# A change to a kernel

A Trainium2 kernel in raw Bass. Each change is traced through the code before it is run; then its result is given, and at the end why.

## The inputs

From the reference program:

~~~python
kernel_name = 'mk_adaln_d1_jaxref_r8_47ba79'
~~~

The reference program's inputs, by name, type and shape:

~~~text
L0_attn_x: float32 [2, 1024, 128]
L0_attn_Wq: float32 [128, 1024]
L0_attn_Wk: float32 [128, 256]
L0_attn_Wv: float32 [128, 256]
L0_attn_Wo: float32 [1024, 128]
L0_ffn_wqkv: float32 [2, 128, 1536]
L0_ffn_q_scale: float32 [2, 64]
L0_ffn_k_scale: float32 [2, 64]
L0_ffn_wo: float32 [2, 512, 128]
L0_ffn_ln_g: float32 [2, 128]
L0_ffn_ln_b: float32 [2, 128]
L0_ffn_w1: float32 [2, 128, 682]
L0_ffn_b1: float32 [2, 682]
L0_ffn_w2: float32 [2, 341, 128]
L0_ffn_b2: float32 [2, 128]
L0_c: float32 [2, 128]
L0_wmod: float32 [128, 768]
~~~

## The kernel

This version passes the check below. Parts that the changes do not touch are left out, as marked.

~~~python
import math
from contextlib import ExitStack
import concourse.bass as bass
import numpy as np
from concourse import mybir
F32 = mybir.dt.float32
F32R = mybir.dt.float32r
ALU = mybir.AluOpType
ACT = mybir.ActivationFunctionType
AX_X = mybir.AxisListType.X
P = 128
B, N, D = 2, 1024, 128
TB = N // P
T = B * TB
H, KV, HD = 16, 4, 64
PAIRS = H // 2
GROUP = H // KV
HEADS = B * H
QW, KW = H * HD, KV * HD
DEPTH, FH, WIN = 2, 8, 64
INNER = FH * HD
# ... lines 22 to 28 left out
def shape_constants():
    f = np.float32
    pos = np.arange(N, dtype=f)
    inv = (f(1.0) / f(10000.0) ** (np.arange(0, HD, 2, dtype=f) / f(HD))).astype(f)
    ang = (pos[:, None] * inv[None, :]).astype(f).astype(np.float64)
    cos, sin = np.cos(ang).astype(f), np.sin(ang).astype(f)
    rope = np.stack([np.concatenate([cos, cos], 1), np.concatenate([sin, -sin], 1)], 1)
    half = np.arange(0, HD, 2, dtype=f)
    base = ((half + f(0.4 * HD)) / f(1.4 * HD)).astype(f)
    power = ((pos - f(N // 2)) / f(WIN // 2)).astype(f)
    scale = np.power(base[None, :].astype(np.float64), power[:, None].astype(np.float64))
    xc, xs = [], []
    for s in (8.0 * scale, 1.0 / scale):
        xc.append(np.concatenate([cos * s, cos * s], 1))
        xs.append(np.concatenate([sin * s, -sin * s], 1))
    xpos = np.stack([np.concatenate(xc, 1), np.concatenate(xs, 1)], 1).astype(f)
    start = 2.0 ** (-2.0 ** (-(math.log2(H) - 3)))
    slopes = np.array([start * start ** i for i in range(H)])
    far = np.arange(N) - (N - 1)
    bias = slopes[None, :, None] * far.reshape(TB, P).T[:, None, :]
    i = (np.arange(P) % WIN)[:, None]
    j = np.arange(2 * WIN)[None, :]
    seen = (j <= i + WIN) & (j >= i)
    mask = np.zeros((P, TB, 2 * WIN), f)
    mask[:] = np.where(seen, 0.0, -1e30)[:, None, :]
    mask[:WIN, 0, :WIN] = -1e30
    first = np.ones((P, T), f)
    first[:, ::TB] = 0.0
    return {
        "ident": np.eye(P, dtype=f),
        "rope": rope.astype(f),
        "xpos": xpos,
        "far": far.astype(f)[None, :],
        "slope": np.tile(slopes.astype(f)[None, :], (P, B)),
        "keybias": np.tile(bias.astype(f), (1, B, 1)),
        "mask": mask,
        "notfirst": first,
    }
def need(eng, sem, count):
    if count > 0:
        eng.wait_ge(sem, count)
def over_tiles(stages, tiles=T):
    for step in range(tiles + max(lag for _, lag in stages)):
        for fn, lag in stages:
            if 0 <= step - lag < tiles:
                fn(step - lag, (step - lag) % 2)
def adaln_block(nc, x, wq, wk, wv, wo, f_wqkv, f_qs, f_ks, f_wo, f_lg, f_lb, f_w1, f_b1, f_w2, f_b2,
                c, wmod, ident_d, rope_d, xpos_d, far_d, slope_d, keybias_d, mask_d, notfirst_d, out):
    qa_d = nc.dram_tensor("qa_scratch", (B, H, P, TB, P), F32, kind="Internal").ap()
# ... lines 78 to 83 stand in the diff
            return lambda name, shape, dt=F32: ctx.enter_context(nc.sbuf_tensor(name, shape, dt))
        def sem(name):
            early_sems.append(nc.alloc_semaphore(name))
            return early_sems[-1]
        early_sems = []
        sb = sb_in(whole)
        psum = whole.enter_context(nc.psum_tensor("psum", [P, 8, 512], F32))
        def banks(a, n=1):
            return psum[:, a:a + n, :].rearrange("p b c -> p (b c)")
        X = sb("X", [P, T, D])
        XF = sb("XF", [P, T, D])
        ident = sb("ident", [P, P])
        rows = sb("rows", [P, B, 4, D])
        minus_half = sb("minus_half", [P, 2 * FH])
        cols = sb("cols", [P, B, 6])
        ga, sbr, cbr, gbr = range(4)
        wo_sb = sb("wo_sb", [P, PAIRS, D])
        fw_qkv = sb("fw_qkv", [P, DEPTH, 3 * INNER])
        fw_o = sb("fw_o", [P, DEPTH, FH // 2, D])
        fw_1 = sb("fw_1", [P, DEPTH, 2 * HID])
        fw_2 = sb("fw_2", [P, DEPTH, HC, D])
        fb_1 = sb("fb_1", [P, DEPTH, 2, HC])
        f_ln = sb("f_ln", [P, DEPTH, 2])
        loaded_late = sem("loaded_late")
        late_loads = []
        with ExitStack() as ph:
            sb = sb_in(ph)
            w_sb = sb("w_sb", [P, QW + 2 * KW])
            rope = sb("rope_sb", [P, TB, 2, HD])
            wmod_sb = sb("wmod_sb", [P, 6 * D])
            cT = sb("cT", [P, B])
            ec = sb("ec", [P, B])
            silu = sb("silu", [P, B])
            silu_wide = sb("silu_wide", [P, B, P])
            guard = sb("guard", [P, B, 2, 2, D])
            bn = sb("bn", [P, 2, 6])
            mv = sb("mv", [P, 2, 2])
            rstd = sb("rstd", [P, 2, 1])
            var_eps = sb("var_eps", [P, 2, 1])
            xn = sb("xn", [P, 2, D])
            hT = sb("hT", [P, 2, P])
            t1 = sb("t1", [P, H + KV, HD])
            t2 = sb("t2", [P, H + KV, HD])
            qk = sb("qk", [P, 2, H + KV, HD])
            qs_ = sb("q_split", [P, 2, H, P], F32R)
            ks_ = sb("k_split", [P, 2, 2, KV, P], F32R)
# ... lines 130 to 132 left out
            ones = sb("ones", [P, KV, 1])
# ... lines 134 to 164 left out
            with nc.Block() as block:
# ... lines 166 to 192 left out
                def _(pool):
                    def late(dst, src):
                        pool.dma_start(dst, src).then_inc(loaded_late, 16)
# ... lines 196 to 220 left out
                def _(act):
# ... lines 222 to 230 left out
                    def take_v(t, s):
                        need(act, qkv_done, t + 1)
                        need(act, v_out[s], 16 * (t // 2))
                        act.activation(v_sb[:, s, :], ps_v, ACT.Copy).then_inc(v_copied, 1)
                    def take_transposed(t, s):
                        need(act, t_out[s], 48 * (t // 2))
                        for g in range(NTR):
                            need(act, tr_done, NTR * t + g + 1)
                            act.activation(tT[:, s, 4 * g:4 * g + 4, :].rearrange("p h c -> p (h c)"),
                                           banks(4 + g % 3), ACT.Copy).then_inc(tr_copied, 1)
                    def high_parts(t, s):
                        need(act, rope_step, 4 * t + 4)
                        need(act, tr_done, NTR * (t - 1))
                        act.activation(qs_[:, s, :, 0:HD], qk[:, s, 0:H, :], ACT.Copy, scale=HD ** -0.5)\
                            .then_inc(high_done, 1)
                        for r in range(2):
                            act.activation(ks_[:, s, 0, :, r * HD:(r + 1) * HD], qk[:, s, H:, :], ACT.Copy)\
# ... lines 248 to 250 left out
                def _(dve):
# ... lines 252 to 255 left out
                    dve.reciprocal(ec[:, :], ec[:, :]).then_inc(silu_step, 1)
                    dve.wait_ge(silu_step, 2)
                    dve.tensor_tensor(silu[:, :], cT[:, :], ec[:, :], ALU.mult).then_inc(silu_step, 1)
# ... lines 259 to 262 left out
                    dve.memset(ones[:, :, :], 1.0).then_inc(const_step, 1)
                    dve.wait_ge(const_step, 2)
                    for s in range(2):
                        dve.tensor_copy(ks_[:, s, 1, :, HD:HD + 1], ones[:, :, :]).then_inc(const_step, 1)
# ... lines 267 to 271 left out
                    for b in range(B):
# ... lines 273 to 275 left out
                        dve.tensor_scalar(guard[:, b, 0, :, :], gates, 0.0, 2.0, ALU.is_ge, ALU.mult)\
# ... lines 277 to 279 left out
                        dve.scalar_tensor_tensor(guard[:, b, 1, :, :], gates, -1.0, guard[:, b, 1, :, :],
                                                 ALU.mult, ALU.max).then_inc(const_step, 1)
                        dve.wait_ge(const_step, 9 + 3 * b)
                        dve.scalar_tensor_tensor(rows[:, b, 0:4:3, :], guard[:, b, 0, :, :], -1.0,
                                                 guard[:, b, 1, :, :], ALU.add, ALU.mult).then_inc(mod_step, 1)
                        dve.tensor_copy(rows[:, b, 1, :], ps[:, 1, :]).then_inc(mod_step, 1)
                        dve.tensor_scalar(rows[:, b, 2, :], ps[:, 2, :], 1.0, None, ALU.add).then_inc(mod_step, 1)
                    dve.tensor_copy(zeros[:, 0, 0:1], ones[:, 0, :]).then_inc(mod_step, 1)
# ... lines 288 to 294 left out
                    def ln_apply(t, s):
                        need(dve, rstd_done, t + 1)
                        need(dve, xT_done, t - 1)
                        dve.tensor_scalar(xn[:, s, :], X[:, t, :], mv[:, s, 0:1], rstd[:, s, :],
                                          ALU.subtract, ALU.mult).then_inc(xn_done, 1)
                    def rotate(t, s):
# ... lines 301 to 303 left out
                        dve.tensor_tensor(t1[:, :, :], ps_qk, cos, ALU.mult).then_inc(rope_step, 1)
                        dve.tensor_tensor(t2[:, :, :], ps_qk, sin, ALU.mult).then_inc(rope_step, 1)
# ... lines 306 to 311 left out
                    def low_parts(t, s):
                        need(dve, high_done, 3 * t + 3)
                        need(dve, tr_done, NTR * (t - 1))
                        dve.scalar_tensor_tensor(qs_[:, s, :, HD:P], qk[:, s, 0:H, :], HD ** -0.5,
                                                 qs_[:, s, :, 0:HD].bitcast(F32), ALU.mult, ALU.subtract)\
                            .then_inc(low_done, 1)
                        dve.tensor_tensor(ks_[:, s, 1, :, 0:HD], qk[:, s, H:, :],
                                          ks_[:, s, 0, :, 0:HD].bitcast(F32), ALU.subtract).then_inc(low_done, 1)
                    over_tiles([(ln_stats, 0), (ln_apply, 0), (rotate, 0), (low_parts, 0)])
                @block.tensor
                def _(pe):
                    pe.wait_ge(ld_mod, 16)
                    pe.wait_ge(silu_step, 3)
                    for m in range(6):
                        last = pe.matmul(banks(7)[:, B * m:B * m + B], wmod_sb[:, m * D:(m + 1) * D],
                                         silu[:, :], start=True, stop=True)
                    last.then_inc(mod_mm, 1)
                    pe.wait_ge(wide_done, B)
                    for b in range(B):
                        pe.matmul(banks(b), silu_wide[:, b, :], wmod_sb[:, 2 * D:6 * D], start=True, stop=True)\
                            .then_inc(mod_mm, 1)
                    pe.wait_ge(ld_w, 64)
                    pe.wait_ge(mod_step, 9)
                    def x_transposed(t, s):
                        need(pe, xn_done, t + 1)
                        need(pe, hT_done, t)
                        pe.transpose(ps_x, xn[:, s, :], ident[:, :]).then_inc(xT_done, 1)
                    def project(t, s):
                        need(pe, hT_done, t + 1)
                        need(pe, rope_step, 4 * t - 2)
                        need(pe, v_copied, t)
                        for n in range(2):
                            pe.matmul(banks(n), hT[:, s, :], w_sb[:, n * 512:(n + 1) * 512], start=True, stop=True)
                        pe.matmul(banks(2)[:, 0:KW], hT[:, s, :], w_sb[:, QW:QW + KW], start=True, stop=True)
                        pe.matmul(ps_v, hT[:, s, :], w_sb[:, QW + KW:], start=True, stop=True).then_inc(qkv_done, 1)
                    def split_transposed(t, s):
                        need(pe, low_done, 2 * t + 2)
                        for g in range(NTR):
                            need(pe, tr_copied, NTR * t + g - 2)
                            for j in range(4):
                                h = 4 * g + j
                                src = qs_[:, s, h, :] if h < H else ks_[:, s, (h - H) // KV, (h - H) % KV, :]
                                last = pe.transpose(banks(4 + g % 3)[:, j * P:(j + 1) * P], src.bitcast(F32),
                                                    ident[:, :])
                            last.then_inc(tr_done, 1)
# ... lines 357 to 362 stand in the diff
            QB = sb("QB", [P, 2, N], F32R)
            KA = sb("KA", [P, 2, N], F32R)
            KB = sb("KB", [P, 2, N], F32R)
            V = sb("V", [P, 2, TB, HD])
            far = sb("far_sb", [P, N])
            slope = sb("slope_sb", [P, HEADS])
            keybias = sb("keybias_sb", [P, HEADS, TB])
            alibi = sb("alibi", [P, 2, N])
            junk = sb("junk", [P, N], mybir.dt.bfloat16)
            M = sb("M", [P, 2, TB])
            mrow = sb("mrow", [TB, 2, P], F32R)
# ... lines 374 to 382 stand in the diff
            ld_m = [sem(f"ld_m{s}") for s in range(2)]
            ld_kv = [sem(f"ld_kv{s}") for s in range(2)]
            qb_zeroed = sem("qb_zeroed")
            alibi_done = sem("alibi_done")
            max_mm = sem("max_mm")
            max_done = sem("max_done")
            m_turned = sem("m_turned")
            mrow_done = sem("mrow_done")
            qk_done = sem("qk_done")
            exp_done = sem("exp_done")
            pv_done = sem("pv_done")
# ... lines 394 to 400 stand in the diff
            def scores(s):
                return banks(2 * s, 2)
            ps_max = banks(4, 2)
            with nc.Block() as block:
                @block.sync
                def _(sp):
                    sp.dma_start(far[:, :], far_d[0].partition_broadcast(P)).then_inc(ld_const, 16)
                    sp.dma_start(slope[:, :], slope_d).then_inc(ld_const, 16)
                    sp.dma_start(keybias[:, :, :], keybias_d).then_inc(ld_const, 16)
                    def load_qa(i, s):
                        sp.dma_start(QA[:, s, :].bitcast(F32).rearrange("p (t c) -> p t c", c=P), qa_d[i // H, i % H])\
                            .then_inc(ld_qa[s], 16)
                    def load_qb(i, s):
                        sp.dma_start(QB[0:HD, s, :].bitcast(F32).rearrange("p (t c) -> p t c", c=P), qa_d[i // H, i % H, 0:HD])\
                            .then_inc(ld_qb[s], 16)
                    def load_m(i, s):
                        need(sp, mrow_done, i + 1)
                        sp.dma_start(QB[HD:HD + 1, s, :].bitcast(F32).rearrange("p (t c) -> p t c", c=P),
                                     mrow[:, s, :].bitcast(F32)).then_inc(ld_m[s], 16)
                    def load_kv(g, s):
                        sp.dma_start(KA[:, s, :].bitcast(F32).rearrange("p (t c) -> p t c", c=P), ka_d[g // KV, g % KV])\
                            .then_inc(ld_kv[s], 16)
# ... lines 423 to 428 stand in the diff
                    sp.wait_ge(qb_zeroed, 4)
                    load_qb(0, 0)
                    load_m(0, 0)
                    def head(i, u):
                        fixed = isinstance(i, int)
                        need(sp, qk_done, TB * i)
                        if u % GROUP == 0 and not (fixed and i // GROUP + 1 >= HEADS // GROUP):
                            need(sp, pv_done, TB * i)
                            load_kv(i // GROUP + 1, (u // GROUP + 1) % 2)
                        if not (fixed and i + 3 >= HEADS):
                            load_qa(i + 3, (u + 3) % 4)
# ... lines 440 to 447 stand in the diff
                        s = u % 2
                        need(pool, den_mm, i - 1)
                        for n, k in enumerate(POOL_SUMS[1:]):
                            need(pool, exp_done, TB * i + k + 1)
                            need(pool, sum_p_done, NP * i + n)
                            first = E[:, POOL_SUMS[0], :] if n == 0 else sum_p[:, s, :]
                            pool.tensor_tensor(sum_p[:, s, :], first, E[:, k % 4, :], ALU.add)\
                                .then_inc(sum_p_done, 1)
                    for i in range(HEADS):
                        head(i, i % 8)
                @block.scalar
                def _(act):
                    act.wait_ge(ld_const, 48)
                    def alibi_row(i, s):
                        need(act, max_done, TB * (i - 1))
                        act.activation(alibi[:, s, :], far[:, :], ACT.Identity,
                                       scale=slope[:, bass.ds(i, 1)])\
                            .then_inc(alibi_done, 1)
                    def take_m(i, s):
                        need(act, m_turned, i + 1)
                        need(act, ld_m[s], 16 * (i // 2))
                        act.activation(mrow[:, s, :], banks(5)[0:TB, 0:P], ACT.Copy).then_inc(mrow_done, 1)
                    def head(i, u):
                        fixed = isinstance(i, int)
# ... lines 472 to 477 stand in the diff
                            if old in POOL_SUMS:
                                need(act, sum_p_done, NP * j + max(1, POOL_SUMS.index(old)))
                            else:
# ... lines 481 to 501 stand in the diff
                    dve.memset(junk[:, :], 0.0).then_inc(qb_zeroed, 1)
                    dve.wait_ge(qb_zeroed, 2)
                    for s in range(2):
                        dve.tensor_copy(QB[HD:P, s, :], junk[HD:P, :]).then_inc(qb_zeroed, 1)
                    def max_step(i, s, k):
                        need(dve, max_mm, TB * i + k + 1)
                        if k == 0:
                            need(dve, alibi_done, i + 1)
                            need(dve, m_turned, i - 1)
                        need(dve, max_done, TB * i + k)
                        dve.tensor_tensor_reduce(junk[:, :], ps_max, alibi[:, s, :], -1.0, BIG, ALU.add, ALU.min,
                                                 M[:, s, k:k + 1]).then_inc(max_done, 1)
                    def sum_step(i, s, n):
                        k = DVE_SUMS[n + 1]
                        need(dve, exp_done, TB * i + k + 1)
                        need(dve, sum_d_done, ND * i + n)
                        if n == 0:
# ... lines 519 to 535 stand in the diff
                            if not (fixed and i + 2 >= HEADS):
# ... lines 537 to 543 stand in the diff
                    for i in range(2):
                        for k in range(TB):
                            max_step(i, i, k)
# ... lines 547 to 552 stand in the diff
                    pe.wait_ge(qb_zeroed, 4)
                    def max_step(i, u, k):
                        s, g = u % 4, (u // GROUP) % 2
                        if k == 0:
                            need(pe, ld_qa[s], 16 * (i // 4 + 1))
                            if u % GROUP == 0:
                                need(pe, ld_kv[g], 48 * (i // 8 + 1))
                            need(pe, mrow_done, 1 if not isinstance(i, int) or i >= 2 else 0)
# ... lines 561 to 567 stand in the diff
                            last = pe.matmul(banks(4 + ch), QA[:, s, k * P:(k + 1) * P],
                                             KA[:, g, ch * 512:(ch + 1) * 512], start=True, stop=True)
                        last.then_inc(max_mm, 1)
                    def turn_m(i, s):
                        need(pe, max_done, TB * (i + 1))
                        pe.transpose(banks(5)[0:TB, 0:P], M[:, s, :], ident[:, :]).then_inc(m_turned, 1)
                    def qk_step(i, u, k):
                        g = (u // GROUP) % 2
                        if k == 0:
                            need(pe, ld_qb[u % 2], 16 * (i // 2 + 1))
                            need(pe, ld_m[u % 2], 16 * (i // 2 + 1))
                        need(pe, exp_done, TB * i + k - 1)
                        for ch in range(2):
                            pe.matmul(scores(k % 2)[:, ch * 512:(ch + 1) * 512], KA[:, g, k * P:(k + 1) * P],
                                      QA[:, u % 4, ch * 512:(ch + 1) * 512], start=True, stop=False)
                        for ch in range(2):
                            last = pe.matmul(scores(k % 2)[:, ch * 512:(ch + 1) * 512], KB[:, g, k * P:(k + 1) * P],
                                             QB[:, u % 2, ch * 512:(ch + 1) * 512], start=False, stop=True)
                        last.then_inc(qk_done, 1)
                    def pv_step(i, u, k):
# ... lines 588 to 594 stand in the diff
                        last.then_inc(pv_done, 1)
                    def denominators(i, s):
# ... lines 597 to 605 stand in the diff
                        for k in range(TB):
                            qk_step(i, u, k)
# ... lines 608 to 614 stand in the diff
                                if not (fixed and i + 1 >= HEADS):
                                    turn_m(i + 1, (u + 1) % 2)
                            if not (fixed and i + 2 >= HEADS):
                                max_step(i + 2, (u + 2) % 8, k)
                            if k > 0:
                                pv_step(i, u, k - 1)
                            elif not (fixed and i == 0):
                                pv_step(i - 1, (u - 1) % 8, TB - 1)
                    for i in range(2):
                        for k in range(TB):
                            max_step(i, i, k)
                    need(pe, max_done, 2 * TB)
                    turn_m(0, 0)
# ... lines 628 to 634 stand in the diff
            ot = sb("ot", [P, 2, PAIRS, P])
            y = sb("y", [P, 2, D])
            bn = sb("bn_o", [P, 2, 6])
            mv = sb("mv_o", [P, 2, 2])
            rstd = sb("rstd_o", [P, 2, 1])
            var_eps = sb("var_eps_o", [P, 2, 1])
            xn = sb("xn_o", [P, 2, D])
            def osem(name):
                return ph.enter_context(nc.semaphore(name))
            staged = osem("staged")
            proj_done = osem("proj_done")
            res_step = osem("res_step")
            rstd_done = osem("rstd_done_o")
            eps_done = osem("eps_done_o")
            mod_step = osem("mod_step_o")
            early_sems.remove(loaded_late)
            nc.clear_and_free_semaphores(early_sems)
            with nc.Block() as block:
                @block.gpsimd
                def _(pool):
                    def ln_rstd(t, s):
                        need(pool, res_step, 4 * t + 4)
                        need(pool, mod_step, 3 * (t - 1))
                        pool.tensor_scalar(var_eps[:, s, :], mv[:, s, 1:2], EPS, None, ALU.add).then_inc(eps_done, 1)
                        need(pool, eps_done, t + 1)
                        pool.tensor_tensor(rstd[:, s, :], var_eps[:, s, :], minus_half[:, 0:1], ALU.pow).then_inc(rstd_done, 1)
                    over_tiles([(ln_rstd, 0)])
                @block.scalar
                def _(act):
                    def stage(t, s):
                        need(act, proj_done, t - 1)
                        act.activation(ot[:, s, :, :], OT[:, t // TB, :, t % TB, :], ACT.Copy).then_inc(staged, 1)
                    over_tiles([(stage, 0)])
                @block.tensor
                def _(pe):
                    pe.wait_ge(loaded_late, 16 * len(late_loads))
                    def project(t, s):
                        need(pe, staged, t + 1)
                        need(pe, res_step, 4 * (t - 2) + 1)
                        for j in range(PAIRS):
                            last = pe.matmul(banks(s)[:, 0:D], ot[:, s, j, :], wo_sb[:, j, :],
                                             start=(j == 0), stop=(j == PAIRS - 1))
                        last.then_inc(proj_done, 1)
                    over_tiles([(project, 0)])
                @block.vector
                def _(dve):
                    def residual(t, s):
                        need(dve, proj_done, t + 1)
                        dve.tensor_tensor(y[:, s, :], banks(s)[:, 0:D], rows[:, t // TB, ga, :], ALU.mult)\
# ... lines 684 to 690 left out
                    def modulate(t, s):
                        need(dve, rstd_done, t + 1)
                        dve.tensor_scalar(xn[:, s, :], X[:, t, :], mv[:, s, 0:1], rstd[:, s, :],
                                          ALU.subtract, ALU.mult).then_inc(mod_step, 1)
                        dve.wait_ge(mod_step, 3 * t + 1)
                        dve.tensor_tensor(xn[:, s, :], xn[:, s, :], rows[:, t // TB, cbr, :], ALU.mult)\
                            .then_inc(mod_step, 1)
                        dve.wait_ge(mod_step, 3 * t + 2)
                        dve.tensor_tensor(XF[:, t, :], xn[:, s, :], rows[:, t // TB, sbr, :], ALU.add)\
# ... lines 700 to 705 left out
        for l in range(DEPTH):
            local_attention_phase(nc, l, psum, X, XF, XA, XS, ident, minus_half, fw_qkv, fw_o, f_qs, f_ks, xpos_d,
                                  mask_d)
            mlp_phase(nc, l, psum, X, XF, XA, XS, ident, minus_half, fw_1, fw_2, fb_1, f_ln, rows, out)
def local_attention_phase(nc, l, psum, X, XF, XA, XS, ident, minus_half, fw_qkv, fw_o, f_qs, f_ks, xpos_d,
                          mask_d):
    def banks(a, n=1):
        return psum[:, a:a + n, :].rearrange("p b c -> p (b c)")
    with ExitStack() as ph:
        def sb(name, shape, dt=F32):
            return ph.enter_context(nc.sbuf_tensor(f"{name}_a{l}", shape, dt))
        def sem(name):
            return ph.enter_context(nc.semaphore(f"{name}_a{l}"))
        NH = 2 * FH
        HR = 8
# ... lines 721 to 740 left out
        den_inv = sb("den_inv", [P, 2, FH])
        EN = sb("EN", [P, 2, FH, 2 * WIN])
# ... lines 743 to 764 left out
        inv_done = sem("inv_done")
# ... lines 766 to 778 left out
        with nc.Block() as block:
            @block.sync
            def _(sp):
# ... lines 782 to 784 left out
                sp.dma_start(scale_row[:, 0, :], f_qs[l].partition_broadcast(P)).then_inc(ld, 16)
                sp.dma_start(scale_row[:, 1, :], f_ks[l].partition_broadcast(P)).then_inc(ld, 16)
# ... lines 787 to 797 left out
            def _(pool):
                def square(t, s):
                    need(pool, raw_done, t + 1)
                    need(pool, ss_done, t)
                    pool.tensor_tensor(sq[:, :, :], raw[:, s], raw[:, s], ALU.mult).then_inc(sq_done, 1)
                def sin_part(t, s):
                    need(pool, sum_done, 2 * (t - 1))
                    sin = xpos[:, t % TB, 1, :, :][:, :, None, :].to_broadcast([P, 2, FH, HD])
                    pool.tensor_tensor(t2[:, s].rearrange("p (q h) d -> p q h d", q=2),
                                       raw[:, s].rearrange("p (q h) d -> p q h d", q=2), sin, ALU.mult)\
# ... lines 808 to 818 left out
            def _(act):
                act.wait_ge(cleared, 1)
                def take_oT(t, s):
                    need(act, pv_done, t + 1)
                    need(act, out_proj, t - 1)
                    act.activation(oT[:, s], banks(7).rearrange("p (j c) -> p j c", c=P), ACT.Copy)\
                        .then_inc(oT_done, 1)
                def take_v(t, s):
# ... lines 827 to 830 left out
                    act.activation(v[:, s, :], banks(2), ACT.Copy).then_inc(v_done, 1)
                def take_qkT(t, s):
                    need(act, qk_turned, 2 * t + 1)
                    need(act, scores_done, t - 1)
                    act.activation(qT[:, s, :, :], banks(3).rearrange("p (j c) -> p j c", c=P), ACT.Copy)\
                        .then_inc(qkT_done, 1)
                    need(act, qkT_done, 3 * t)
                    act.activation(kT[:, s, :, 0:WIN], kT[:, 1 - s, :, P:P + WIN], ACT.Copy).then_inc(qkT_done, 1)
                    need(act, qk_turned, 2 * t + 2)
                    act.activation(kT[:, s, :, WIN:WIN + P], banks(4).rearrange("p (j c) -> p j c", c=P), ACT.Copy)\
                        .then_inc(qkT_done, 1)
                def take_hT(t, s):
                    need(act, v_proj, t - HR + 1)
                    need(act, hT_done, 3 * t)
                    act.activation(hT[HD:P, t % HR, 0:1], hT[HD:P, (t - 1) % HR, P:P + 1], ACT.Copy,
                                   scale=0.0 if t % TB == 0 else 1.0).then_inc(hT_done, 1)
                    need(act, x_turned, t + 1)
                    act.activation(hT[0:HD, t % HR, 0:P], ps_x[0:HD, :], ACT.Copy).then_inc(hT_done, 1)
                    act.activation(hT[HD:P, t % HR, 1:P + 1], ps_x[HD:P, :], ACT.Copy).then_inc(hT_done, 1)
# ... lines 850 to 855 left out
                def take_raw(t, s):
# ... lines 857 to 859 left out
                    act.activation(raw[:, s], ps_qk, ACT.Copy).then_inc(raw_done, 1)
                def take_eT(t, s):
                    need(act, pv_done, t - 1)
                    for n in range(2):
                        need(act, e_turned, 2 * t + n + 1)
                        act.activation(ET[:, s, 4 * n:4 * n + 4, :], banks(3 + n).rearrange("p (h c) -> p h c", c=P),
                                       ACT.Copy).then_inc(eT_done, 1)
# ... lines 867 to 869 left out
            def _(dve):
# ... lines 871 to 875 left out
                dve.tensor_tensor(tables, tables, scale_row[:, :, :].rearrange("p q d -> p (q d)")[:, None, :]
                                  .to_broadcast([P, 2 * TB, 2 * HD]), ALU.mult).then_inc(tab_done, 1)
# ... lines 878 to 885 left out
                def residual(t, s):
                    need(dve, out_proj, t + 1)
                    dve.tensor_tensor(XA[:, t, :], banks(2)[:, 0:D], XF[:, t, :], ALU.add).then_inc(xa_done, 1)
                def finish(t, s):
# ... lines 890 to 897 left out
                    dve.tensor_tensor(qk[:, s], qk[:, s], rinv[:, s, :][:, :, None].to_broadcast([P, NH, HD]),
                                      ALU.mult).then_inc(qk_done, 1)
# ... lines 900 to 903 left out
                def cos_part(t, s):
# ... lines 905 to 907 left out
                    dve.tensor_tensor(t1[:, :, :].rearrange("p (q h) d -> p q h d", q=2),
                                      raw[:, s].rearrange("p (q h) d -> p q h d", q=2), cos, ALU.mult)\
                        .then_inc(cos_done, 1)
                def normalise(t, s):
                    need(dve, exp_done, FH * (t + 1))
                    need(dve, norm_done, t - 1)
                    dve.reciprocal(den_inv[:, s, :], den[:, s, :]).then_inc(inv_done, 1)
                    need(dve, inv_done, t + 1)
                    need(dve, e_turned, 2 * (t - 1))
                    dve.tensor_tensor(EN[:, s, :, :], E[:, s, :, :],
                                      den_inv[:, s, :][:, :, None].to_broadcast([P, FH, 2 * WIN]), ALU.mult)\
# ... lines 919 to 922 left out
            def _(pe):
                def turn_qk(t, s):
                    need(pe, qk_done, t + 1)
                    need(pe, qkT_done, 3 * t)
                    for n in range(2):
                        need(pe, eT_done, 2 * (t + SCORES - 1 - TURN_E) + n + 1)
                        for j in range(4):
                            src = qk[:, s, 8 * n + 2 * j:8 * n + 2 * j + 2, :].rearrange("p h d -> p (h d)")
                            last = pe.transpose(banks(3 + n)[:, j * P:(j + 1) * P], src, ident[:, :])
                        last.then_inc(qk_turned, 1)
                def project_out(t, s):
# ... lines 934 to 936 left out
                    for j in range(FH // 2):
                        last = pe.matmul(banks(2)[:, 0:D], oT[:, s, j, :], fw_o[:, l, j, :], start=(j == 0),
                                         stop=(j == FH // 2 - 1))
                    last.then_inc(out_proj, 1)
                def turn_x(t, s):
                    need(pe, hT_done, 3 * t)
                    need(pe, oT_done, t - OUT + 1)
                    pe.transpose(ps_x, XF[:, t, :], ident[:, :]).then_inc(x_turned, 1)
                def project_qk(t, s):
                    need(pe, hT_done, 3 * (t + 1))
                    need(pe, raw_done, t)
                    for n in range(2):
                        last = pe.matmul(banks(n), hT[:, t % HR, 0:P], fw_qkv[:, l, n * INNER:(n + 1) * INNER],
                                         start=True, stop=True)
                    last.then_inc(qk_proj, 1)
                def multiply_qk(t, s):
                    need(pe, qkT_done, 3 * (t + 1))
                    need(pe, max_done, FH * t)
                    for h in range(FH):
                        a = HD * (h % 2)
                        for w in range(2):
                            last = pe.matmul(banks(5 + h % 2)[WIN * w:WIN * w + WIN, (h // 2) * P:(h // 2 + 1) * P],
# ... lines 959 to 961 left out
                    last.then_inc(scores_done, 1)
                def turn_e(t, s):
# ... lines 964 to 966 left out
                    for n in range(2):
                        for j in range(4):
                            last = pe.transpose(banks(3 + n)[:, j * P:(j + 1) * P], EN[:, s, 4 * n + j, :], ident[:, :])
                        last.then_inc(e_turned, 1)
                def multiply_v(t, s):
# ... lines 972 to 974 left out
                    for h in range(FH):
                        need(pe, eT_done, 2 * t + h // 4 + 1)
                        a = HD * (h % 2)
                        for w in range(2):
                            last = pe.matmul(banks(7)[a:a + HD, (h // 2) * P + WIN * w:(h // 2) * P + WIN * w + WIN],
                                             (v if w else vp)[:, s, h * HD:(h + 1) * HD],
                                             ET[:, s, h, WIN * w:WIN * w + WIN], start=True, stop=True)
                    last.then_inc(pv_done, 1)
# ... lines 983 to 989 left out
def mlp_phase(nc, l, psum, X, XF, XA, XS, ident, minus_half, fw_1, fw_2, fb_1, f_ln, rows, out):
    def banks(a, n=1):
        return psum[:, a:a + n, :].rearrange("p b c -> p (b c)")
    with ExitStack() as ph:
        def sb(name, shape, dt=F32):
            return ph.enter_context(nc.sbuf_tensor(f"{name}_m{l}", shape, dt))
        def sem(name):
            return ph.enter_context(nc.semaphore(f"{name}_m{l}"))
# ... lines 998 to 1025 left out
        with nc.Block() as block:
# ... lines 1027 to 1063 left out
            def _(dve):
# ... lines 1065 to 1076 left out
                def ln_apply(t, s):
                    need(dve, rstd_done, t + 1)
                    need(dve, x_turned, t - 1)
                    for n, src in enumerate((XA[:, t, 0:D // 2], XS[:, t, :])):
                        dve.tensor_scalar(xn[:, s, n * (D // 2):(n + 1) * (D // 2)], src, mv[:, s, 0:1], rstd[:, s, :],
                                          ALU.subtract, ALU.mult).then_inc(xn_done, 1)
                def gated(t, s):
                    need(dve, w1_mm, 2 * t + 2)
                    need(dve, w2_mm, t - 1)
                    for j, n in enumerate(width):
                        need(dve, gelu_done, HC * t + j + 1)
                        dve.scalar_tensor_tensor(act_in[0:n, s, j, :], banks(2 * s + 1)[0:n, j * P:(j + 1) * P],
                                                 fb_1[0:n, l, 0, j:j + 1], gate[0:n, s, j, :], ALU.add, ALU.mult)\
                            .then_inc(u_done, 1)
                def residual(t, s):
                    need(dve, w2_mm, t + 1)
                    dve.tensor_tensor(XF[:, t, :], banks(4 + s)[:, 0:D], XA[:, t, :], ALU.add).then_inc(xf_done, 1)
                    if last_layer:
                        dve.wait_ge(xf_done, t + 1)
                        dve.tensor_tensor(y[:, s, :], XF[:, t, :], rows[:, t // TB, 3, :], ALU.mult).then_inc(y_done, 1)
# ... lines 1097 to 1101 left out
            def _(pe):
# ... lines 1103 to 1106 left out
                def hidden(t, s):
                    need(pe, hT_done, t + 1)
                    for m in range(2):
                        need(pe, u_done if m else gelu_done, HC * (t - 1))
                        off = 0 if m else HID
                        for j, n in enumerate(width):
                            last = pe.matmul(banks(2 * s + m)[0:n, j * P:(j + 1) * P],
                                             fw_1[:, l, off + j * P:off + j * P + n], hT[:, s, :],
                                             start=True, stop=True)
                        last.then_inc(w1_mm, 1)
                def project(t, s):
                    need(pe, u_done, HC * (t + 1))
                    need(pe, (res_done if last_layer else xf_done), t - 1)
                    for j, n in enumerate(width):
                        rows_in = n + (j == HC - 1)
                        last = pe.matmul(banks(4 + s)[:, 0:D], act_in[0:rows_in, s, j, :], fw_2[0:rows_in, l, j, :],
                                         start=(j == 0), stop=(j == HC - 1))
                    last.then_inc(w2_mm, 1)
# ... lines 1125 to 1128 left out
_OUTS = [((B, N, D), 'float32')]
def kernel(**inputs):
# ... lines 1131 to 1135 left out
    for name, a in given.items():
        arrays[f"in_{name}_dram"] = a
        args.append(nc.dram_tensor(f"in_{name}_dram", a.shape, mybir.dt.from_np(a.dtype), kind="ExternalInput").ap())
    for i, (shape, dtype) in enumerate(_OUTS):
        args.append(nc.dram_tensor(f"out_{i}_dram", shape, mybir.dt.from_np(np.dtype(dtype)),
                                   kind="ExternalOutput").ap())
# ... lines 1142 to 1144 left out
~~~

## The check

Each version is built for the chip and then run in the instruction-level simulator with its race detector on. The run must end, and the outputs must be finite and agree with the reference within bounds. A version can fail by a data race, a semaphore race, a deadlock, NaN or inf, wrong values, a read of memory that it has not written, or a refusal by the build. The simulator fills memory that was never written with NaN and refuses most reads of bytes that still belong to an earlier tile.

## Change 1, to the kernel above

~~~diff
--- before.py
+++ after.py
@@ -78,6 +78,7 @@
     ka_d = nc.dram_tensor("ka_scratch", (B, KV, P, TB, P), F32, kind="Internal").ap()
     kb_d = nc.dram_tensor("kb_scratch", (B, KV, P, TB, P), F32, kind="Internal").ap()
     v_d = nc.dram_tensor("v_scratch", (B, KV, P, TB, HD), F32, kind="Internal").ap()
+    inv_d = nc.dram_tensor("inverse_scratch", (2, N), F32, kind="Internal").ap()
     with ExitStack() as whole:
         whole.enter_context(nc.allow_non_contiguous_dma(reason="a few columns of biases"))
         def sb_in(ctx):
@@ -357,6 +358,7 @@
                     over_tiles([(x_transposed, 0), (project, 0), (split_transposed, 1)])
         mid = ExitStack()
         OT = sb_in(mid)("OT", [P, B, PAIRS, TB, P])
+        DQ = N // 4
         with ExitStack() as ph:
             sb = sb_in(ph)
             QA = sb("QA", [P, 4, N], F32R)
@@ -374,9 +376,9 @@
             E = sb("E", [P, 4, N])
             sum_p = sb("sum_p", [P, 2, N])
             sum_d = sb("sum_d", [P, 2, N])
-            den_sb = XF[:, 0:4, :].rearrange("p t d -> p (t d)")
-            den_inv = XF[:, 4:8, :].rearrange("p t d -> p (t d)")
-            ones = sb("ones_m", [P, HD])
+            den_inv = XF[:, 0:DQ // P, :].rearrange("p t d -> p (t d)")
+            inv_wide = XF[:, 4:8, :].rearrange("p t d -> p (t d)")
+            ones = sb("ones_m", [P, 32])
             ld_const = sem("ld_const")
             ld_qa = [sem(f"ld_qa{s}") for s in range(4)]
             ld_qb = [sem(f"ld_qb{s}") for s in range(2)]
@@ -394,7 +396,8 @@
             sum_p_done = sem("sum_p_done")
             sum_d_done = sem("sum_d_done")
             den_mm = sem("den_mm")
-            den_copied = sem("den_copied")
+            inv_out = sem("inv_out")
+            inv_in = sem("inv_in")
             inv_done = sem("inv_done")
             o_done = sem("o_done")
             NP, ND = len(POOL_SUMS) - 1, len(DVE_SUMS) - 1
@@ -423,6 +426,14 @@
                         sp.dma_start(KB[:, s, :].bitcast(F32).rearrange("p (t c) -> p t c", c=P), kb_d[g // KV, g % KV])\
                             .then_inc(ld_kv[s], 16)
                         sp.dma_start(V[:, s, :, :], v_d[g // KV, g % KV]).then_inc(ld_kv[s], 16)
+                    def spread_inverse(i, s):
+                        need(sp, inv_done, i + 1)
+                        sp.dma_start(inv_d[s].rearrange("(c n) -> c n", n=DQ), den_inv[0:P:32, :]).then_inc(inv_out, 16)
+                        need(sp, inv_out, 16 * (i + 1))
+                        need(sp, o_done, 2 * i)
+                        for ch in range(2):
+                            sp.dma_start(inv_wide[HD * ch:HD * ch + HD, :],
+                                         inv_d[s, ch * 512:(ch + 1) * 512].partition_broadcast(HD)).then_inc(inv_in, 16)
                     load_kv(0, 0)
                     for i in range(3):
                         load_qa(i, i)
@@ -440,8 +451,11 @@
                         if not (fixed and i + 1 >= HEADS):
                             load_qb(i + 1, (u + 1) % 2)
                             load_m(i + 1, (u + 1) % 2)
+                        if i > 0:
+                            spread_inverse(i - 1, (i - 1) % 2)
                     for i in range(HEADS):
                         head(i, i % 8)
+                    spread_inverse(HEADS - 1, (HEADS - 1) % 2)
                 @block.gpsimd
                 def _(pool):
                     def head(i, u):
@@ -472,6 +486,8 @@
                         if not (fixed and i + 2 >= HEADS):
                             alibi_row(i + 2, u % 2)
                         for k in range(TB):
+                            if k == 3 and not (fixed and i + 1 >= HEADS):
+                                take_m(i + 1, (u + 1) % 2)
                             need(act, qk_done, TB * i + k + 1)
                             need(act, pv_done, TB * i + k - 3)
                             j, old = (i, k - 4) if k >= 4 else (i - 1, k + 4)
@@ -481,21 +497,11 @@
                                 need(act, sum_d_done, ND * j + max(1, DVE_SUMS.index(old)))
                             kb = keybias[:, i, k:k + 1]
                             act.activation(E[:, k % 4, :], scores(k % 2), ACT.Exp, bias=kb).then_inc(exp_done, 1)
-                            if k == 3:
-                                if not (fixed and i == 0):
-                                    need(act, den_mm, i)
-                                    need(act, inv_done, i - 1)
-                                    act.activation(den_sb[:, :], banks(4), ACT.Copy).then_inc(den_copied, 1)
-                                if not (fixed and i + 1 >= HEADS):
-                                    take_m(i + 1, (u + 1) % 2)
                     alibi_row(0, 0)
                     alibi_row(1, 1)
                     take_m(0, 0)
                     for i in range(HEADS):
                         head(i, i % 8)
-                    act.wait_ge(den_mm, HEADS)
-                    act.wait_ge(inv_done, HEADS - 1)
-                    act.activation(den_sb[:, :], banks(4), ACT.Copy).then_inc(den_copied, 1)
                 @block.vector
                 def _(dve):
                     dve.memset(ones[:, :], 1.0).then_inc(qb_zeroed, 1)
@@ -519,17 +525,18 @@
                             need(dve, den_mm, i - 1)
                         first = E[:, DVE_SUMS[0] % 4, :] if n == 0 else sum_d[:, s, :]
                         dve.tensor_tensor(sum_d[:, s, :], first, E[:, k % 4, :], ALU.add).then_inc(sum_d_done, 1)
+                    def invert(i):
+                        need(dve, den_mm, i + 1)
+                        need(dve, inv_out, 16 * i)
+                        dve.reciprocal(den_inv[:, :], banks(4)[:, 0:DQ]).then_inc(inv_done, 1)
                     def divide(i, u):
-                        need(dve, den_copied, i + 1)
-                        need(dve, o_done, i)
-                        dve.reciprocal(den_inv[:, :], den_sb[:, :]).then_inc(inv_done, 1)
-                        need(dve, inv_done, i + 1)
+                        need(dve, inv_in, 32 * (i + 1))
                         need(dve, pv_done, TB * (i + 1))
                         for ch in range(2):
                             a, r = HD * ch, HD * (u % 2)
                             dst = OT[r:r + HD, i // H, (i % H) // 2, 4 * ch:4 * ch + 4, :].rearrange("p t c -> p (t c)")
-                            last = dve.tensor_tensor(dst, banks(6 + u % 2)[a:a + HD, :], den_inv[a:a + HD, :], ALU.mult)
-                        last.then_inc(o_done, 1)
+                            dve.tensor_tensor(dst, banks(6 + u % 2)[a:a + HD, :], inv_wide[a:a + HD, :], ALU.mult)\
+                                .then_inc(o_done, 1)
                     def head(i, u):
                         fixed = isinstance(i, int)
                         for k in range(TB):
@@ -537,7 +544,9 @@
                                 max_step(i + 2, u % 2, k)
                             if k == 0 and not (fixed and i == 0):
                                 sum_step(i - 1, (u - 1) % 2, 1)
-                            if k == 4 and not (fixed and i == 0):
+                            if k == 3 and not (fixed and i == 0):
+                                invert(i - 1)
+                            if k == 7 and not (fixed and i == 0):
                                 divide(i - 1, (u - 1) % 8)
                             if k == 6:
                                 sum_step(i, u % 2, 0)
@@ -547,6 +556,7 @@
                     for i in range(HEADS):
                         head(i, i % 8)
                     sum_step(HEADS - 1, (HEADS - 1) % 2, 1)
+                    invert(HEADS - 1)
                     divide(HEADS - 1, (HEADS - 1) % 8)
                 @block.tensor
                 def _(pe):
@@ -561,7 +571,7 @@
                         need(pe, max_done, TB * i + k)
                         if k == 3:
                             if not isinstance(i, int) or i >= 3:
-                                need(pe, den_copied, i - 2)
+                                need(pe, inv_done, i - 2)
                             if not isinstance(i, int) or i >= 2:
                                 need(pe, mrow_done, i)
                         for ch in range(2):
@@ -588,7 +598,7 @@
                         g = (u // GROUP) % 2
                         need(pe, exp_done, TB * i + k + 1)
                         if k == 0:
-                            need(pe, o_done, i - 1)
+                            need(pe, o_done, 2 * (i - 1))
                         for ch in range(2):
                             last = pe.matmul(banks(6 + u % 2)[HD * ch:HD * ch + HD, :], V[:, g, k, :],
                                              E[:, k % 4, ch * 512:(ch + 1) * 512], start=(k == 0), stop=(k == TB - 1))
@@ -597,9 +607,9 @@
                         need(pe, sum_p_done, NP * (i + 1))
                         need(pe, sum_d_done, ND * (i + 1))
                         for n, part in enumerate((sum_p, sum_d)):
-                            for ch in range(2):
-                                last = pe.matmul(banks(4)[HD * ch:HD * ch + HD, :], ones[:, :],
-                                                 part[:, s, ch * 512:(ch + 1) * 512], start=(n == 0), stop=(n == 1))
+                            for c in range(4):
+                                last = pe.matmul(banks(4)[32 * c:32 * c + 32, 0:DQ], ones[:, :],
+                                                 part[:, s, c * DQ:(c + 1) * DQ], start=(n == 0), stop=(n == 1))
                         last.then_inc(den_mm, 1)
                     def head(i, u):
                         fixed = isinstance(i, int)
@@ -608,7 +618,7 @@
                             if k == 3:
                                 if fixed and i + 2 >= HEADS:
                                     need(pe, mrow_done, i + 1)
-                                    need(pe, den_copied, i - 1)
+                                    need(pe, inv_done, i - 1)
                                 need(pe, max_done, min(TB * (i + 2) + 3, TB * HEADS) if fixed else TB * (i + 2) + 3)
                                 if not (fixed and i == 0):
                                     denominators(i - 1, (u - 1) % 2)
@@ -628,7 +638,7 @@
                     for i in range(HEADS):
                         head(i, i % 8)
                     pv_step(HEADS - 1, (HEADS - 1) % 8, TB - 1)
-                    pe.wait_ge(den_copied, HEADS - 1)
+                    pe.wait_ge(inv_done, HEADS - 1)
                     denominators(HEADS - 1, (HEADS - 1) % 2)
         with ExitStack() as ph:
             sb = sb_in(ph)
~~~

### Trace

1. Hunks in order.
- Line 78: new DRAM scratch `inv_d`, (2, 1024) fp32.
- Line 357: `DQ = N // 4` = 256.
- Line 374: `den_sb` goes. `den_inv` becomes XF tiles 0 to 1 (256 columns), `inv_wide` XF tiles 4 to 7 (512 columns), and `ones` becomes [P, 32].
- Line 394: semaphore `den_copied` goes; `inv_out` and `inv_in` come.
- Lines 423 and 440: SP gains `spread_inverse`, called at the end of `head(i)` for i-1 and once after the loop.
- Lines 472 and 481: on ACT, `take_m(i + 1)` moves ahead of the k = 3 exp, and the copy of bank 4 goes.
- Lines 519, 537, 547: DVE gains `invert` at k = 3; `divide` moves from k = 4 to k = 7; `o_done` now rises by 2 per head.
- Lines 561, 608, 628: PE waits on `den_copied` become waits on `inv_done`.
- Line 588: `o_done` count doubled.
- Line 597: denominators become four 32-partition products into bank 4, columns 0 to 255.

2. Scratch and DMA shapes. `den_inv[0:P:32, :]` is 4 partitions by 256 columns, and `inv_d[s].rearrange("(c n) -> c n", n=DQ)` is 4 by 256. The partition step is in dim 0, where the Trainium skill's SBUF page says partitions come from. The broadcast reads 512 values onto 64 partitions, the shape of `inv_wide[HD * ch:HD * ch + HD, :]`. Chunk ch covers c = 2ch and 2ch+1, which matches the column split. This closes.

3. Denominator matmuls. `banks(4)[32 * c:32 * c + 32, 0:DQ]` has M = 32, outputs starting at partitions 0, 32, 64, 96, and `ones` of 32 columns. Each group lies in its own quadrant, and the skill's PSUM page makes groups in different quadrants of one bank independent, so the start flag at n = 0 clears no other group's bits. All 128 partitions of columns 0 to 255 are written, which is what the reciprocal reads. Closed.

4. Semaphore counts. `inv_out` rises by 16 per head; SP waits for `16 * (i + 1)` and `invert(i)` waits for `16 * i`. `inv_in` rises by 32 per head, and `divide(i)` waits for `32 * (i + 1)`. Could the broadcasts for i+1 fill the count for i? They are issued only after `need(sp, o_done, 2 * i)`, with the next index in place of i, so the previous divide has already passed. That wait also protects `inv_wide` from being overwritten while read. The DRAM readback follows `need(sp, inv_out, 16 * (i + 1))`, so it sees landed data. `o_done` at PE is `2 * (i - 1)`, two increments per head. The counts agree.

5. The ACT move. In head i, `take_m(i + 1)` waits for `m_turned` i+2, made by PE `turn_m(i + 1)` after `qk_step(i, 3)`. That qk step needs `exp_done` 8i + 2, the exps of k = 0 and 1, which ACT has issued before `take_m`. The k = 2 exp is issued before it too. PE's other waits there, `max_done` 8(i+2) + 3 and the sums of head i-1, do not need the k = 3 exp. No cycle arises from the move itself.

6. The `inv_done` waits on PE, against the place of `invert` on DVE. PE `max_step` at k = 3 has `if not isinstance(i, int) or i >= 3: need(pe, inv_done, i - 2)`, and then the two max matmuls into banks 4 and 5, with `last.then_inc(max_mm, 1)`. PE head i calls it as `max_step(i + 2, (u + 2) % 8, k)`, so in head i the wait is for `inv_done` to reach i.

`inv_done` is incremented only by the reciprocal in `invert`. In DVE head i, each k first runs `max_step(i + 2, u % 2, k)`; after it comes `if k == 3 and not (fixed and i == 0): invert(i - 1)`. The DVE step starts with `need(dve, max_mm, TB * i + k + 1)`. Does that need the PE step that waits for invert?

7. Trips by hand.
- Head 0: PE `max_step(2, 2, 3)` has i = 2, below 3, so there is no `inv_done` wait; it needs `mrow_done` 2 from `take_m(1)`. DVE calls no invert. This head can proceed.
- Head 1, k = 0 to 2: PE runs `max_step(3, ., 0..2)`, bringing `max_mm` to 27; DVE answers, bringing `max_done` to 27.
- Head 1, k = 3, PE: after `qk_step(1, 3)` it waits for `max_done` 27, which is met. `denominators(0, 0)` gives `den_mm` 1, and `turn_m(2, 0)` follows. Then `max_step(3, 3, 3)` needs `max_done` 27, met, and `inv_done` 1.
- Head 1, k = 3, DVE: `max_step(3, 1, 3)` needs `max_mm` 3*8 + 3 + 1 = 28. Only the PE step just named raises it from 27 to 28. `invert(0)`, the source of `inv_done` 1, is the next DVE call after that wait.

PE waits for `inv_done` 1 before issuing the matmul that gives `max_mm` 28; DVE waits for `max_mm` 28 before issuing the reciprocal that gives `inv_done` 1. Neither stream can pass.

8. Is there another producer or a skipped branch? `fixed` is true and HEADS = 32, so `i + 2 >= HEADS` is false at i = 1, and both max steps run. No `invert` stands before head 1: the DVE prologue shows only `max_step` for heads 0 and 1. SP waits for `inv_done` but does not raise it. In the earlier version `den_copied` came from ACT, which did not wait for `max_mm` 28, so the matching PE wait was satisfiable. Moving the release of bank 4 onto DVE behind the max step creates the cycle.

9. Remaining places. SP `spread_inverse(0, 0)` in head 1 also waits for `inv_done` 1 and stalls with them. `divide` at k = 7 would lie after `invert`, and SP has no wait there that needs the later divide, so it adds no second cycle. In heads 30 and 31 `need(pe, inv_done, i - 1)` asks only for an older invert, and the final `inv_done` HEADS - 1 is likewise old. The tail order sum, invert, divide is consistent.

10. Weighing. Shapes, quadrants and DMA counts hold in the printed lines. The crossed waits in head 1 at k = 3 do not depend on timing: every schedule reaches PE waiting for `inv_done` 1 and DVE waiting for `max_mm` 28. No race, bad value or unwritten read was found ahead of it. The forecast is that the run stops in the attention phase, with PE and DVE waiting on each other for ever.

Verdict before the run: it deadlocks (chance of passing: 3 in 100).

### Result

The version deadlocked.

~~~text
DeadlockException: Deadlock detected!
simulate(): machine quiescent with 5 timeline(s) still parked — deadlock:
  Core 0: DVE waits for PE, PE waits for DVE.
  Core 0: DVE is stuck at I-3738 (EventSemaphore, just before kernel.py:518): max_mm (Sem143) is 27 and must be >= 28. PE I-5125 (Matmult, kernel.py:578) would add 1, but comes 2 instructions after I-5123, where PE is stuck; 228 more instructions would add to it.
  Core 0: PE is stuck at I-5123 (EventSemaphore, just before kernel.py:578): inv_done (Sem155) is 0 and must be >= 1. DVE I-3741 (Reciprocal, kernel.py:531) would add 1, but comes 3 instructions after I-3738, where DVE is stuck; 31 more instructions would add to it.
  Core 0: ACT is stuck at I-2522 (EventSemaphore, just before kernel.py:499): qk_done (Sem147) is 12 and must be >= 13. PE I-5133 (Matmult, kernel.py:594) would add 1, but comes 8 instructions after I-5123, where PE is stuck; 243 more instructions would add to it.
  Core 0: SP is stuck at I-1691 (DMACopy, kernel.py:431): inv_done (Sem155) is 0 and must be >= 1. DVE I-3741 (Reciprocal, kernel.py:531) would add 1, but comes 3 instructions after I-3738, where DVE is stuck; 31 more instructions would add to it.
  Core 0: PL is stuck at I-2069 (EventSemaphore, just before kernel.py:468): exp_done (Sem148) is 12 and must be >= 13. ACT I-2523 (Activation, kernel.py:499) would add 1, but comes 1 instruction after I-2522, where ACT is stuck; 243 more instructions would add to it.
~~~

## Trying a fix

Steps 6 to 8 already found this. PE, stuck at `inv_done` 0 of 1, holds back the matmul for `max_mm` 28; DVE, stuck at `max_mm` 27 of 28, holds back the reciprocal in `invert(0)`. The repair is to place `invert(i - 1)` before `max_step` at k = 3.

~~~diff
--- before.py
+++ after.py
@@ -541,10 +541,10 @@
                         fixed = isinstance(i, int)
                         for k in range(TB):
+                            if k == 3 and not (fixed and i == 0):
+                                invert(i - 1)
                             if not (fixed and i + 2 >= HEADS):
                                 max_step(i + 2, u % 2, k)
                             if k == 0 and not (fixed and i == 0):
                                 sum_step(i - 1, (u - 1) % 2, 1)
-                            if k == 3 and not (fixed and i == 0):
-                                invert(i - 1)
                             if k == 7 and not (fixed and i == 0):
                                 divide(i - 1, (u - 1) % 8)
~~~

At k = 3 DVE has answered max steps 0 to 2, so PE can pass `max_done`, issue `denominators(i - 1)` and raise `den_mm`. The reciprocal then needs only that and the older `inv_out`, and its `inv_done` frees the next max matmul. `divide` at k = 7 finds `inv_in` supplied by SP in the same head. The remaining risk is a fault in the new DMA path that the deadlock hid, though its counts and overwrites trace as ordered. Chance of passing: 88 in 100.

The patched version passed the check.

The patched version passed, so the counts and the DMA path of all 32 heads ran to the end with correct outputs; it was not run on a chip. The patch cures the fault and keeps every part of the change. The wait for `den_mm` that DVE now meets before its max step of k = 3 orders nothing new between the two: PE issues `denominators(i - 1)` before the max matmuls of k = 3, and those matmuls wait for the reciprocal in any case.

## Why change 1 failed

The deciding rule comes from the code: two streams deadlock when each waits ahead of the increment that the other needs. Before the change PE waited for `den_copied`, which ACT raised with no wait on `max_mm`. A chip would hang too; the Trainium skill's page on debugging hangs names unsatisfiable waits as a cause.

The trace in hindsight. Steps 6 and 7 decided it. Step 8 has one false phrase: "the DVE prologue shows only `max_step` for heads 0 and 1". The printed prologue also holds memsets and `tensor_copy` calls; none raises `inv_done`, so the conclusion stands.

The result settles step 5: ACT is parked at `qk_done` 13, the exp of k = 4 in head 1, so the moved `take_m` was passed. It also shows SP stalled as step 9 said. Steps 2 to 4 lie mostly past the stop; the patched version, which keeps those lines, ran them. No second fault showed.

To carry over. When the release of a buffer, here a PSUM bank, moves to an engine that also waits for the buffer's next writer, check that the release does not stand behind a wait for a write which itself waits for that release.
